# A change to a kernel

A Trainium2 kernel in raw Bass. Each change is traced through the code before it is run; then its result is given, and at the end why.

## The inputs

From the reference program:

~~~python
kernel_name = 'mk_gnn_preln_d4_gnn_r16_e433c6'
~~~

The reference program's inputs, by name, type and shape:

~~~text
x: float32 [6250, 32]
src: int32 [106250]
dst: int32 [106250]
edge_weight: float32 [106250]
L0_gnn_Wq: float32 [32, 32]
L0_gnn_Wk: float32 [32, 32]
L0_gnn_Wv: float32 [32, 32]
L0_gnn_Wo: float32 [32, 32]
L1_gnn_W1: float32 [32, 64]
L1_gnn_b1: float32 [64]
L1_gnn_g1w: float32 [64]
L1_gnn_g1b: float32 [64]
L1_gnn_g1a: float32 [64]
L1_gnn_W2: float32 [64, 64]
L1_gnn_b2: float32 [64]
L1_gnn_g2w: float32 [64]
L1_gnn_g2b: float32 [64]
L1_gnn_g2a: float32 [64]
L1_gnn_W3: float32 [64, 64]
L1_gnn_b3: float32 [64]
L1_gnn_g3w: float32 [64]
L1_gnn_g3b: float32 [64]
L1_gnn_g3a: float32 [64]
L1_gnn_W4: float32 [64, 64]
L1_gnn_b4: float32 [64]
L1_gnn_g4w: float32 [64]
L1_gnn_g4b: float32 [64]
L1_gnn_g4a: float32 [64]
L1_gnn_W5: float32 [64, 32]
L1_gnn_b5: float32 [32]
L1_gnn_g5w: float32 [32]
L1_gnn_g5b: float32 [32]
L1_gnn_g5a: float32 [32]
L2_gnn_W_fc: float32 [64, 32]
L2_gnn_W_attn: float32 [1, 128]
L2_gnn_W_encK: float32 [64, 64]
L2_gnn_b_encK: float32 [64]
L2_gnn_W_p1: float32 [64, 64]
L2_gnn_b_p1: float32 [64]
L2_gnn_W_p2: float32 [64, 64]
L2_gnn_b_p2: float32 [64]
L2_gnn_K_w0: float32 [64, 64]
L2_gnn_K_b0: float32 [64]
L2_gnn_K_w1: float32 [64, 64]
L2_gnn_K_b1: float32 [64]
L2_gnn_K_w2: float32 [64, 64]
L2_gnn_K_b2: float32 [64]
L2_gnn_U_w0: float32 [64, 64]
L2_gnn_U_b0: float32 [64]
L2_gnn_U_w1: float32 [64, 64]
L2_gnn_U_b1: float32 [64]
L2_gnn_U_w2: float32 [64, 64]
L2_gnn_U_b2: float32 [64]
L2_gnn_D: float32 [32, 32]
L3_gnn_W: float32 [64, 32]
L3_gnn_b: float32 [32]
~~~

## The kernel

This version passes the check below. Parts that the changes do not touch are left out, as marked.

~~~python
from contextlib import ExitStack
import concourse.bass as bass
from concourse import mybir
F32, I32, BF16, F16 = mybir.dt.float32, mybir.dt.int32, mybir.dt.bfloat16, mybir.dt.float16
ALU, ACT, AX = mybir.AluOpType, mybir.ActivationFunctionType, mybir.AxisListType
P = 128
N = 6250
NT = 50
NR = P * NT
NS = 49
ALIAS = NS * P
E = 106250
# ... lines 13 to 19 left out
HEADS, DH = 4, 8
# ... lines 21 to 24 left out
HALF, QUARTER = NR // 2, NR // 4
# ... lines 26 to 44 left out
    at, out = 0, {}
# ... lines 46 to 54 left out
    at, out = 0, {}
# ... lines 56 to 60 left out
def build(nc, x_in, src_in, dst_in, src_t_in, w_in, weights_in, vectors_in, out):
    ctx = ExitStack()
    with ctx:
# ... lines 64 to 69 left out
        S = Semaphores()
# ... lines 71 to 96 left out
        norm_cols = sb("norm_cols", [P, 24])
        dis = sb("dis", [P, NT])
# ... lines 99 to 136 left out
        def region(at, n):
            assert at + n <= SIZE
            return arena[:, at:at + n]
        ps = ctx.enter_context(nc.psum_tensor("ps", [P, 8 * 512], F32))
        bank = [ps[:, k * 512:(k + 1) * 512] for k in range(8)]
# ... lines 142 to 144 left out
        def nodes(buf, f):
            return buf[:, 0:NT * f].rearrange("p (t f) -> p t f", f=f)
        def scalars(i):
            return small[:, i * NT:(i + 1) * NT]
        def over(col, f):
            return col.unsqueeze(2).broadcast_to([P, col.shape[1], f])
# ... lines 151 to 156 left out
        def turned(buf, f, at=0):
            return buf[:, at * CJ:(at + f) * CJ].rearrange("p (f j) -> p j f", f=f)
        def by_feature(buf, f, at=0):
# ... lines 160 to 164 left out
        def ready(dve, name):
            dve.drain()
            dve.sem_inc(S["made" if name in MADE else name], 1)
        def await_shown(engine, name):
            engine.wait_ge(S["shown"], SHOWN.index(name) + 1)
        def await_made(engine, name):
            engine.wait_ge(S["made"], MADE.index(name) + 1)
# ... lines 172 to 174 left out
        TB = {n: dram("t_" + n, (NR, f)) for n, f in (("kv", 64), ("q", 32), ("a2", 64), ("ka", 128), ("gk", 32), ("b33", 33))}
        SORTED = dram("sorted", (EP + 2, 3))
        ROW = {n: dram("row_" + n, (NR, 1)) for n in ("dis", "count_d", "count_s", "a_src", "a_dst")}
        SPILL = dram("spill", (P, 6500))
        KEEP = {n: dram("keep_" + n, (P, HALF)) for n in ("k0", "k1")}
        HOT = dram("hot", (P, NR))
        BEFORE = [t for t in range(NT) if t * 23 % NT < 23]
        WEIGHED = dram("weighed_cells", (4 * len(BEFORE) * P, HALF))
        CELLS = {n: dram("cells_" + n, ((DUMP + 13) * PITCH, 1), dt) for n, dt in (("w", F32), ("c", F16))}
        TURNED = dram("cells_turned", (NR, NR), F16)
# ... lines 185 to 216 left out
        HOT_HALF = [region(0, HALF), region(32100, HALF)]
# ... lines 218 to 227 left out
        VROWS, VROWS5 = region(28000, 64)[0:29, :], region(28064, 32)[0:4, :]
        FOLD_I = region(28200, 2 * P).bitcast(I32)
        SEARCH = region(32100, 4 * J)
        SEARCHED = region(35428, J)
        ZERO = region(37092, 2048)
        ZERO16 = ZERO.bitcast(F16)
# ... lines 234 to 244 stand in the diff
        EXPO = {"attend": [region(11200 + b * QUARTER, QUARTER) for b in range(4)],
                "back": [region(9600 + b * QUARTER, QUARTER) for b in range(4)]}
        TANH = {"attend": [region(17600 + b * QUARTER, QUARTER) for b in range(4)],
                "back": [region(19200 + b * QUARTER, QUARTER) for b in range(4)]}
        OTHER = {"attend": [region(32100, HALF), region(37092, HALF)], "back": [region(16000, HALF), region(37092, HALF)]}
        NUM = {"attend": [region(40292, HALF)] * 2, "back": OTHER["back"]}
        X1S, HX, QN = region(25600, 33 * NT), region(27250, 1600), region(28850, 33 * NT)
        AHEAD_TANH = [region(9600 + b * QUARTER, QUARTER) for b in range(2)]
        AHEAD = [region(12800 + b * HALF, HALF) for b in range(3)]
        AHEAD_OTHER = [region(22400 + b * HALF, HALF) for b in range(2)]
        AHEAD_EXP, AHEAD_SQUARE = ps[:, 0:QUARTER], ps[:, 2048:2048 + QUARTER]
        RING = [region(b * HALF, HALF) for b in range(3)] + [region(27250, HALF), region(40292, HALF)]
        KA, A2N = region(19200, 2 * HALF), region(40292, HALF)
        K2 = region(1600, HALF)
        K0, K1 = region(37092, HALF), region(40292, HALF)
        UNIT_AT = {"hsum": 0, "dh1": 0, "mean": 8064}
        UNITS = {n: [region(at + b * QUARTER, QUARTER).bitcast(F16) for b in range(4)] for n, at in UNIT_AT.items()}
        HOT_PART = {"hsum": region(6400, HALF), "mean": region(14464, HALF)}
        PIECES = {"dh1": region(21248, 2400).bitcast(BF16).rearrange("p (t f) -> p t f", f=96)}
        for n, at in (("hsum", 16000), ("mean", 17664)):
            PIECES[n] = region(at, 1600).bitcast(F16).rearrange("p (t f) -> p t f", f=64)
        REST = region(6400, 1600)
        SUMS3 = region(6400, NR)
        SUMS2 = {"hsum": region(9600, HALF), "mean": region(32100, HALF)}
# ... lines 269 to 279 left out
        HD = region(0, 2 * HALF)
        HFM, COUNT64S = region(19200, HALF), region(22400, HALF)
        DFM1, DFM2, DD = region(16000, HALF), region(12800, HALF), region(37092, HALF)
        GK = region(24000, QUARTER)
        DX = [region(37092 + b * 2048, 2048) for b in range(2)]
        DM, DOUT = [region(41188, 2048), region(34148, 2048)], [region(19200, 2048), region(32100, 2048)]
        DMASK = [ps[:, b * 1024:b * 1024 + 32 * CJ] for b in range(2)]
        B33, DHF, GN, YN = region(32100, 33 * NT), region(33750, 1600), region(35428, 33 * NT), region(33750, 33 * NT)
        MASK = ps[:, 0:32 * CJ]
        SPREAD = ps[:, 3072:3072 + 32 * CJ]
        SHRINK = ps[:, 1024:1024 + HEADS * (DH + 1) * CJ]
        EXPS = ps[:, 2304:2304 + HEADS * CJ]
        IOTA_S, COUNTING = ps[:, 2432:2560], ps[:, 2560:2560 + NT]
# ... lines 293 to 299 stand in the diff
        PASSES = ["scores", "umlp", "dsum"]
        TURN = {n: k for k, n in enumerate(PASSES)}
        FREE = {n: TURN[n] * (IT + 1) for n in TURN}
        SCANNED = {n: TURN[n] * (2 * IT + 1) for n in TURN}
        PREPARED = {n: TURN[n] * 2 * IT for n in TURN}
        LOADS = {"scores": 16, "umlp": 32, "dsum": 16}
        LOADED = {"scores": 0, "umlp": 16 * IT, "dsum": 48 * IT}
        CREDIT = 16
        STORED = {n: CREDIT + TURN[n] * 16 * IT for n in TURN}
        FILLS = 9
# ... lines 310 to 315 left out
        DEPTH = {n: d for n, d, _ in PRODUCTS}
        WIDTH = {n: w for n, _, w in PRODUCTS}
        def batches(name):
            n, per = -(-NT // (P // DEPTH[name])), min(4, 512 // WIDTH[name])
            return [(g, min(per, n - g)) for g in range(0, n, per)]
        FIRST, total = {}, 0
# ... lines 322 to 328 stand in the diff
        STEP, total = {}, 0
        for name, n in STEPS:
            STEP[name] = total
            total += n
        TAKES, taken = {}, [0] * TILES
        for layer in range(1, 6):
            TAKES[f"gcn{layer}"] = []
            for t in range(NS + 1):
                TAKES[f"gcn{layer}"].append((t % TILES, taken[t % TILES]))
                taken[t % TILES] += 1
# ... lines 339 to 365 left out
        def w_of(name, copy, rows_in, cols_out):
            a = WAT[name][0] + copy * cols_out
            return weights[copy * rows_in:(copy + 1) * rows_in, a:a + cols_out]
# ... lines 369 to 396 left out
        def product_dve(dve, name, take_out, cols_out):
            k, per = FIRST[name], P // DEPTH[name]
            for i, (g, n) in enumerate(batches(name)):
                dve.wait_ge(S["product"], k + i + 1)
                got = psO[(k + i) % 2][:, 0:n * per * cols_out].rearrange("p (t f) -> p t f", f=cols_out)
                end = min((g + n) * per, NT)
                take_out(slice(g * per, end), got[:, 0:end - g * per, :]).then_inc(S["product_taken"], 1)
# ... lines 404 to 518 left out
        def finish_act(act, name, it, b, f, table, scanned, to):
            act.wait_ge(S["scanned"], it * 2 + (SCANNED[name] + b + 2))
            act.copy(rows(to, f), turned(scanned, f))
            act.drain()
            act.dma_start(chunk(table, it, b), rows(to, f)).then_inc(S[f"stored{b}"], 16)
        def scan(dve, mask, buf, f, kept, at=0, to=None, wide=32, goes_on=None):
            to = buf if to is None else to
# ... lines 526 to 528 left out
            for a in range(0, f, wide):
                n = min(f - a, wide)
                piece = slice((at + a) * CJ, (at + a + n) * CJ)
                dve.tensor_tensor_scan(to[:, piece], mask[:, 0:n * CJ], buf[:, piece], 0.0, ALU.mult, ALU.add)
            dve.drain()
            return dve.tensor_copy(kept[:, at:at + f], by_feature(to, f, at)[:, :, CJ - 1])
# ... lines 535 to 561 left out
        def ends_pool(pool, name, o, f, to):
# ... lines 563 to 569 left out
            for t in range(NT):
                fetch(pool, to[:, t * f:(t + 1) * f], R[f], o.end[:, t:t + 1]).then_inc(S["ends"], 16)
        def tiles_sp(sp, name):
            for t, (b, n) in enumerate(TAKES[name]):
                if n:
                    sp.wait_ge(S[f"tile_done{b}"], n)
                source = tile_rows("w", t)[:, 0, 0:NR] if t < NS else HOT
# ... lines 577 to 582 stand in the diff
            size = 458 if f == 64 else 400
            def add(tile, rows_of, first, last):
                for k in range(-(-width // size)):
                    at, m = k * size, min(size, width - k * size)
                    for g in range(groups):
# ... lines 588 to 602 stand in the diff
            dve.tensor_copy(carry[P - f:P, 0:P], beyond(f)[0]).then_inc(S["beyond_out"], 1)
            dve.wait_ge(S["beyond_turned"], layer)
            dve.tensor_copy(spread_carry[:, 0:f], beyond(f)[1]).then_inc(S["beyond_out"], 1)
        def await_dense(engine, name):
            b, n = TAKES[name][-1]
            engine.wait_ge(S[f"tile_done{b}"], n + 1)
        def counts_layer_pe(pe, name, source):
            pe.wait_ge(S["fm_taken"], STEP[name])
            pe.wait_ge(S["sums_read"], 2)
            for k in range(8):
                a = slice(64 * (k // 4), 64 * (k // 4) + 64)
                for h in range(2):
                    at = QUARTER * h + 400 * (k % 4)
                    last = pe.matmul(bank[k][64 * h:64 * h + 64, 0:400], WK[a], source[a, at:at + 400],
                                     start=True, stop=True, skip_group_check=True)
                last.then_inc(S["fm_made"], 1)
        def layer_pe(pe, name, weight, rows_in, source, came=None, after=None):
            for k in range(8):
                if came is not None:
                    pe.wait_ge(S[came], k % 4 + 1)
                pe.wait_ge(S["fm_taken"], STEP[name] if after is None else STEP[after] + k + 1)
                for h in range(2):
                    copy = h if rows_in == 64 else 2 * h + k // 4
                    at = 400 * (k if rows_in == 64 else k % 4)
                    a = slice(copy * rows_in, (copy + 1) * rows_in)
                    last = pe.matmul(bank[k][64 * h:64 * h + 64, 0:400], weight(copy), source[a, at:at + 400],
                                     start=True, stop=True, skip_group_check=True)
                last.then_inc(S["fm_made"], 1)
        groups_done = [0]
        def to_nodes_pe(pe, name, source, rows_in, f, weight, banks, more=()):
            pe.wait_ge(S["fm_taken"], STEP[name])
            per = 512 // f
            def pieces_of(t, depth):
                if depth == 96:
                    return [(slice(0, P), slice(0, 96), slice(t * P, t * P + P), 0)]
                if depth == "halves":
                    base, within = t * P // HALF * QUARTER, t * P % HALF
                    g, at = within // QUARTER, within % QUARTER
                    n = min(P, QUARTER - at)
                    out = [(slice(0, n), slice(64 * g, 64 * g + 64), slice(base + at, base + at + n), g)]
                    if n < P:
                        out.append((slice(n, P), slice(64, P), slice(base, base + P - n), 1))
                    return out
                width = NR * depth // P
                g, at = t * P // width, t * P % width
                n = min(P, width - at)
                out = [(slice(0, n), slice(g * depth, (g + 1) * depth), slice(at, at + n), g)]
                if n < P:
                    out.append((slice(n, P), slice((g + 1) * depth, (g + 2) * depth), slice(0, P - n), g + 1))
                return out
            group = 0
            for t in range(NT):
                to = banks[t // per][:, t % per * f:(t % per + 1) * f]
                for rows_out, a, at, g in pieces_of(t, rows_in):
                    if g != group and t % per:
                        last.then_inc(S["group_done"], 1)
                        groups_done[0] += 1
                        pe.wait_ge(S["group_done"], groups_done[0])
                    group = g
                    last = pe.matmul(to[rows_out], source[a, at], weight(g), start=True, stop=not more, skip_group_check=True)
                for k, (other, depth, other_weight) in enumerate(more):
                    for rows_out, a, at, g in pieces_of(t, depth):
                        last = pe.matmul(to[rows_out], other[a, at], other_weight(g), start=False, stop=k == len(more) - 1,
                                         skip_group_check=True)
                if t % per == per - 1 or t == NT - 1:
                    last.then_inc(S["fm_made"], 1)
        def gradient_pe(pe, source, weight, first):
            if not first:
                pe.wait_ge(S["fm_taken"], STEP["dhf"])
            for t in range(NT):
                to = bank[4 + t // 16][:, t % 16 * 32:t % 16 * 32 + 32]
# ... lines 674 to 684 left out
                elif t % 16 == 15 or t == NT - 1:
                    last.then_inc(S["fm_made"], 1)
        def to_features_pe(pe, name, source, banks):
            for k in range(7):
                pe.wait_ge(S["fm_taken"], STEP[name] + max(0, k + 1 - banks))
# ... lines 690 to 693 left out
                last.then_inc(S["fm_made"], 1)
# ... lines 695 to 697 left out
        def node_banks(name, f, banks, first=0, height=NT):
            per = 512 // f
            for k in range(-(-height // per)):
                n = min(per, height - k * per)
                yield (STEP[name] + k + 1, slice(first + k * per, first + k * per + n),
                       banks[k][:, 0:n * f].rearrange("p (t f) -> p t f", f=f))
# ... lines 704 to 721 left out
        def units_sp(sp, name):
            for i, which, t, n, b, at in UNIT_TAKES[name]:
                if name != "dh1" and t == 0:
                    if HOTS[name] + i > 0:
                        sp.wait_ge(S["hot_done"], HOTS[name] + i)
                    sp.dma_start(HOT_PART[name], HOT[:, which * HALF:(which + 1) * HALF]).then_inc(S["hot_part"], 16)
# ... lines 728 to 859 left out
        def weigh_act(act, name, own):
# ... lines 861 to 863 left out
            for k, used, b, _, phase, t, h in pieces(name, (0, 1)):
# ... lines 865 to 867 left out
                if name == "attend" and k == 1:
                    await_made(act, "alias_spread")
# ... lines 870 to 897 left out
        def weigh_pe(pe, name, own, phase):
            made = {(t, h): (k, b) for k, _, b, _, _, t, h in pieces(name, (phase,))}
            j, height = PHASES[name].index(phase), HEIGHT[name]
            for t in range(height):
                if t == NS and phase == 0:
                    pe.wait_ge(S["alias_whole"], 48)
                for h in range(2):
                    if (t, h) in made:
                        k, b = made[t, h]
                        pe.wait_ge(S["weighed"], k + 1)
                        sum_piece(pe, own, t, h, (EXPO[name][b], TANH[name][b]), t == height - 1).then_inc(S["weights_used"], 1)
                    else:
                        p, n = RING_TAKES[sum(reads_of(i) for i in range(j * NT + t)) + h]
                        pe.wait_ge(came(p), 16 * (n + 1))
                        sum_piece(pe, own, t, h, (RING[p][:, 0:QUARTER], RING[p][:, QUARTER:HALF]), t == height - 1).then_inc(gone(p), 1)
# ... lines 913 to 927 left out
        def ahead_act(act):
# ... lines 929 to 937 left out
            for i in range(len(todo)):
                act.drain()
                act.wait_ge(S["weighed"], base + max(0, 2 * i - 1))
                act.activation(AHEAD_EXP, AHEAD_TANH[i % 2], ACT.Exp, scale=0.5, bias=half[:]).then_inc(S["weights_made"], 1)
# ... lines 942 to 963 left out
        def ahead_sp(sp):
            base = 4 * NS
            todo = list(ahead())
            def load(j):
# ... lines 968 to 970 left out
                sp.dma_start(PART[p], TURNED[t * P:(t + 1) * P, phase * HALF:(phase + 1) * HALF], max_dma_last_dim=1600).then_inc(S[f"part{p}"], 16)
# ... lines 972 to 988 left out
        def numerators_pe(pe, name, phase):
            base = 16 * ("attend", "back").index(name) + 8 * PHASES[name].index(phase)
            for kind in range(2):
                a = slice(64 * kind, 64 * kind + 33)
                pe.wait_ge(S["sums_taken"], base + (2 if kind == 0 else 8))
                for r in range(NT // 2):
# ... lines 995 to 998 left out
                    if r % 15 == 14 or r == NT // 2 - 1:
                        last.then_inc(S["fm_made"], 1)
        def back_sp(sp, reads):
            read = [(k, h) for k in range(2 * NT) for h in range(reads_of(k))]
            for i in reads:
# ... lines 1004 to 1012 left out
                to = RING[p] if t in BEFORE else RING[p][:, 0:QUARTER].bitcast(F16)
                sp.dma_start(to, source, max_dma_last_dim=1600).then_inc(came(p), 16)
        def halves_sp(sp):
            c_rows = CELLS["c"][0:NR * PITCH, :].rearrange("(r c) o -> r (c o)", c=PITCH)
            waited = 0
            for k in range(2 * NS):
# ... lines 1019 to 1022 left out
                sp.dma_start(PART[b], tile_rows("c", t)[:, 0, phase * HALF:(phase + 1) * HALF], max_dma_last_dim=1600).then_inc(S[f"part{b}"], 16)
                if k == NS + 2:
                    edges_sp(sp)
                if k == NS + 8:
                    await_made(sp, "edges_made")
                    sp.dma_start(HOT_READ, HOT[:, 0:HALF]).then_inc(S["hot_part"], 16)
# ... lines 1029 to 1033 left out
        def turn_sp(sp, c_rows, u):
# ... lines 1035 to 1039 left out
            sp.dma_start_transpose(TT[u % 2], c_rows[half_at:half_at + HALF, t * P:(t + 1) * P]).then_inc(S[f"turn_read{u % 2}"], 16)
        def turned_sp(sp, u):
            t, half_at = u // 2, u % 2 * HALF
            sp.wait_ge(S[f"turn_read{u % 2}"], 16 * (u // 2 + 1))
            sp.dma_start(TURNED[t * P:(t + 1) * P, half_at:half_at + HALF], TT[u % 2]).then_inc(S[f"turn_kept{u % 2}"], 16)
# ... lines 1045 to 1070 left out
        def count_dve(dve, it, b):
            for u in range(8):
# ... lines 1073 to 1078 left out
                dve.tensor_tensor(hi.rearrange("p (c q) -> p c q", q=NT + 1)[:, :, 0:NT],
                                  IOTA_S[:, 0:NT].unsqueeze(1).broadcast_to([P, GROUP, NT]),
                                  over(hi_q[:, at], NT), ALU.is_equal).then_inc(S["count_hot"], 1)
# ... lines 1082 to 1112 left out
        def starts_pe(pe):
            await_made(pe, "count_made")
# ... lines 1115 to 1120 left out
        def rank_dve(dve):
            with dve.Fori(0, IT) as it:
                for k in range(16):
# ... lines 1124 to 1131 left out
                    dve.tensor_tensor(hi.rearrange("p (c q) -> p c q", q=NT + 1)[:, :, 0:NT],
                                      IOTA[:, 0:NT].unsqueeze(1).broadcast_to([P, GROUP, NT]),
                                      over(hi_q[:, at], NT), ALU.is_equal).then_inc(S["rank_hot"], 1)
# ... lines 1135 to 1144 left out
        def rank_pe(pe):
# ... lines 1146 to 1166 left out
            with pe.Fori(0, IT) as it:
                for k in range(16):
# ... lines 1169 to 1177 left out
                    for i in range(GROUP):
                        to = bank[5 + k % 2][:, i * (NT + 1):(i + 1) * (NT + 1)]
# ... lines 1180 to 1293 left out
        def hot_dve(dve):
            target = norm_cols[:, 18:19]
            for t in range(NT):
                to = HOT_HALF[t * P // HALF][:, t * P % HALF:t * P % HALF + P]
                dve.tensor_scalar(to, digits[:], float(t * P), target, ALU.add, ALU.is_equal)
# ... lines 1299 to 1305 left out
        def norm_dve(dve, layer, f, banks, width, size, other, fm):
            for k in range(-(-width // size)):
                at, m = k * size, min(size, width - k * size)
                dve.scalar_tensor_tensor(fm[:, at:at + m], banks[k][:, 0:m], 1.0, other[:, at:at + m], ALU.mult, ALU.mult,
                                         accum_out=norm_cols[:, 8 + k:9 + k])
        def norm_finish_dve(dve, layer, f, n_sums, fm, vecs):
            b, gw, gb, ga, c = vecs
            dve.drain()
            dve.tensor_reduce(c(0), norm_cols[:, 8:8 + n_sums], AX.X, ALU.add)
# ... lines 1315 to 1322 left out
            dve.scalar_tensor_tensor(OWN[:, 0:fm.shape[1]], fm, c(3), fm, ALU.subtract, ALU.mult, accum_out=c(0))
# ... lines 1324 to 1339 left out
            ready(dve, "norm_made")
        def norm_pe(pe, layer, f):
            for k in (2 * layer - 1, 2 * layer):
                pe.wait_ge(S["part_sum"], k)
                pe.matmul(bank[7][:, 0:1], fold[f][:], norm_cols[:, 0:1], start=True, stop=True, skip_group_check=True).then_inc(S["node_sum"], 1)
        def norm_act(act, layer, fm, relu=True):
# ... lines 1346 to 1353 stand in the diff
        def scores_ends_dve(dve):
            top, both, shifts = sums[:, 0:4], sums[:, 4:8], sums[:, 8:20]
            scale = lambda i: over(sums[:, 20 + 4 * i:24 + 4 * i], DH + 1)
            heads = lambda a: a.rearrange("p (h k) -> p h k", h=HEADS)
            for b in range(2):
                dve.wait_ge(S[f"stored{b}"], STORED["scores"] + 16 * IT)
# ... lines 1360 to 1378 left out
            dve.tensor_tensor(heads(carry[:, LEFT]), heads(carry[:, LEFT]), scale(0), ALU.mult)
            ready(dve, "carry_scaled")
            dve.wait_ge(S["crossed"], 1)
            dve.tensor_tensor(heads(joined[:, LEFT]), heads(joined[:, LEFT]), scale(1), ALU.mult)
            dve.tensor_tensor(heads(T[:, 0:HK]), heads(bank[3][:, LEFT]), scale(2), ALU.mult)
# ... lines 1384 to 1396 left out
        def _(dve):
# ... lines 1398 to 1414 left out
            dve.sem_inc(S["made"], 1)
# ... lines 1416 to 1492 left out
            dve.wait_ge(S["filled"], 16 * FILLS)
# ... lines 1494 to 1497 left out
            for it in range(IT):
                for b in range(2):
# ... lines 1500 to 1543 left out
                    dve.tensor_tensor(left.rearrange("p (h k j) -> p j h k", h=HEADS, k=DH + 1)[:, :, :, 0:DH],
                                      rows(G[b], 64)[:, :, 32:64].rearrange("p j (h d) -> p j h d", d=DH),
                                      EXPS.rearrange("p (h j) -> p j h", h=HEADS).unsqueeze(3).broadcast_to([P, CJ, HEADS, DH]),
                                      ALU.mult).then_inc(S[f"free{b}"], 1)
                    dve.drain()
                    dve.tensor_tensor(parts(SHRINK), heads(step).unsqueeze(2).broadcast_to([P, HEADS, DH + 1, CJ]),
                                      MASK[:, 0:CJ].unsqueeze(1).unsqueeze(1).broadcast_to([P, HEADS, DH + 1, CJ]), ALU.mult)
                    dve.tensor_tensor(carried.rearrange("p (h k) -> p h k", h=HEADS), carry[:, LEFT].rearrange("p (h k) -> p h k", h=HEADS),
                                      over(side[b][:, 0:HEADS], DH + 1), ALU.mult)
# ... lines 1553 to 1563 left out
            ends = nodes(ENDS41, 41)
# ... lines 1565 to 1570 left out
            attn = nodes(ATTN, 32)
            sums_of = ends[:, :, HEADS:40].rearrange("p t (h k) -> p t h k", h=HEADS)
            den = nodes(DEN, 4)
# ... lines 1574 to 1577 left out
            dve.tensor_tensor(attn.rearrange("p t (h d) -> p t h d", d=DH), sums_of[:, :, :, 0:DH],
                              den.unsqueeze(3).broadcast_to([P, NT, HEADS, DH]), ALU.mult)
# ... lines 1580 to 1584 left out
            dve.tensor_tensor(dis[:], scalars(2), scalars(3), ALU.mult)
            dve.drain()
            dve.tensor_scalar(dis[:, NS - 1:NS], dis[:, NS - 1:NS], real[:], None, ALU.mult)
            dve.memset(dis[:, NS:NT], 0.0)
            ready(dve, "dis_made")
            product_dve(dve, "Wo", plain(nodes(TMP2, 32)), 32)
            x, h = nodes(XRES, 32), nodes(HN2, 32)
            dve.drain()
            dve.tensor_tensor(x, x, nodes(TMP2, 32), ALU.add)
            dve.drain()
            norm_relu(dve, 2, h, x, nodes(TMP2, 32))
            dve.tensor_tensor(nodes(OWN, 32), h, over(dis[:], 32), ALU.mult)
            ready(dve, "own_made")
            dve.wait_ge(S["hot_kept"], 32)
# ... lines 1599 to 1604 stand in the diff
                if layer == 1:
                    for k in range(4):
                        dve.tensor_tensor(OWN[:, 400 * k:400 * k + 400], bank[4 + k][:, 0:400], DIS32[:, 400 * k:400 * k + 400],
                                          ALU.mult).then_inc(S["agg_taken"], 1)
                    for k in range(8):
                        dve.wait_ge(S["fm_made"], STEP["W1"] + k + 1)
                        dve.tensor_scalar(FM[:, 400 * k:400 * k + 400], bank[k][:, 0:400], 1.0, 0.0, ALU.mult, ALU.add,
                                          accum_out=norm_cols[:, 8 + k:9 + k]).then_inc(S["fm_taken"], 1)
                    norm_finish_dve(dve, 1, 64, 8, FM, norm_vectors(1))
                elif layer < 5:
                    norm_dve(dve, layer, 64, bank[0:7], HALF, 458, DIS64, FM)
                    norm_finish_dve(dve, layer, 64, 7, FM, norm_vectors(layer))
                else:
# ... lines 1618 to 1627 stand in the diff
                dve.tensor_tensor(x[:, t, :], x[:, t, :], got, ALU.add).then_inc(S["fm_taken"], 1)
            dve.drain()
            norm_relu(dve, 8, h[:, :, 0:32], x, nodes(FM, 32))
            dve.memset(h[:, :, 32], 1.0)
            for vec, to in ((FC_S, a_src), (FC_D, a_dst)):
                dve.tensor_tensor(nodes(FM, 32), h[:, :, 0:32], vec.unsqueeze(1).broadcast_to([P, NT, 32]), ALU.mult)
                dve.drain()
                dve.tensor_reduce(to[:], nodes(FM, 32), AX.X, ALU.add)
# ... lines 1636 to 1638 left out
            ready(dve, "x1_made")
            await_shown(dve, "a_dst_turned")
            dve.tensor_copy(last_row[0:NT], bank[6][0:NT, 0:P])
            ready(dve, "a_dst_row")
            dve.wait_ge(S["alias_whole"], 16)
            dve.tensor_scalar(joined[:], ident[:], a_dst[:, NS:NT], None, ALU.mult)
            ready(dve, "alias_diag")
            await_shown(dve, "alias_row")
            dve.wait_ge(S["other1"], 16)
            dve.tensor_copy(OTHER["attend"][1][:, HALF - P:HALF], bank[7][:, 0:P])
            ready(dve, "alias_spread")
            hx, qn = nodes(HX, 32), QN.rearrange("p (t f) -> p t f", f=33)
            for phase in PHASES["attend"]:
# ... lines 1652 to 1656 left out
                for made, t, got in node_banks(f"attend{phase}0", 33, bank, NT // 2 * phase, NT // 2):
                    dve.wait_ge(S["fm_made"], made)
                    dve.tensor_scalar(rden[:, t], got[:, :, 32], 0.5, None, ALU.max)
# ... lines 1660 to 1662 left out
                    dve.tensor_tensor(hx[:, t, :], got[:, :, 0:32], over(rden[:, t], 32), ALU.mult).then_inc(S["fm_taken"], 1)
                for made, t, got in node_banks(f"attend{phase}1", 33, bank[4:8], NT // 2 * phase, NT // 2):
                    dve.wait_ge(S["fm_made"], made)
                    dve.tensor_copy(qn[:, t, :], got).then_inc(S["fm_taken"], 1)
                if phase == 1:
                    edges_dve(dve)
            ready(dve, "A_in")
            ready(dve, "hx_made")
# ... lines 1671 to 1673 left out
            a2 = nodes(A2N, 64)
            def split_a(t, got):
                dve.tensor_copy(a2[:, t, :], got[:, :, 64:P])
                return dve.tensor_tensor(both[:, t, 64:P], got[:, :, 0:64],
                                         A_BIAS.unsqueeze(1).broadcast_to([P, got.shape[1], 64]), ALU.add)
# ... lines 1679 to 1685 left out
            for k in range(8):
                at = slice(400 * k, 400 * k + 400)
                dve.wait_ge(S["fm_made"], STEP["K0"] + k + 1)
                dve.scalar_tensor_tensor(K0[:, at], K0[:, at], K_COUNT, bank[k][:, 0:400], ALU.mult, ALU.add).then_inc(S["k0_summed"], 1)
            for made, t, got in node_banks("KW", 64, bank):
                dve.wait_ge(S["fm_made"], made)
                dve.tensor_copy(both[:, t, 0:64], got).then_inc(S["fm_taken"], 1)
# ... lines 1693 to 1753 left out
            for name, fm in (("H", HFM), ("D", DFM1)):
                for k in range(7):
                    dve.wait_ge(S["fm_made"], STEP[name] + k + 1)
                    to, got = by_feature_of(fm, k, 7)
                    dve.tensor_copy(to, got).then_inc(S["fm_taken"], 1)
# ... lines 1759 to 1761 left out
            for k in range(8):
                at = slice(400 * k, 400 * k + 400)
                dve.wait_ge(S["fm_made"], STEP["dK"] + k + 1)
                dve.tensor_tensor(HFM[:, at], bank[k][:, 0:400], COUNT64S[:, at], ALU.add).then_inc(S["fm_taken"], 1)
            for k in range(8):
                at = slice(400 * k, 400 * k + 400)
                dve.wait_ge(S["fm_made"], STEP["dK2"] + k + 1)
                dve.scalar_tensor_tensor(HFM[:, at], K1[:, at], 0.0, bank[k][:, 0:400], ALU.is_gt, ALU.mult).then_inc(S["fm_taken"], 1)
# ... lines 1770 to 1773 left out
            for k in range(8):
                at = slice(400 * k, 400 * k + 400)
                dve.wait_ge(S["fm_made"], STEP["dK1"] + k + 1)
                dve.tensor_tensor(HFM[:, at], K0[:, at], bank[k][:, 0:400], ALU.mult).then_inc(S["fm_taken"], 1)
            for made, t, got in node_banks("GK", 32, bank):
                dve.wait_ge(S["fm_made"], made)
                dve.tensor_copy(nodes(GK, 32)[:, t, :], got).then_inc(S["fm_taken"], 1)
# ... lines 1781 to 1809 left out
            for k in range(7):
                dve.wait_ge(S["fm_made"], STEP["DD"] + k + 1)
                to, got = by_feature_of(DFM2, k, 4)
                dve.tensor_copy(to, got).then_inc(S["fm_taken"], 1)
            dhf = nodes(DHF, 32)
            for made, t, got in node_banks("dhf", 32, bank[4:8]):
                dve.wait_ge(S["fm_made"], made)
                dve.tensor_copy(dhf[:, t, :], got).then_inc(S["fm_taken"], 1)
# ... lines 1818 to 1836 left out
            for phase in PHASES["back"]:
                weigh_dve(dve, "back", phase)
                numerators_dve(dve, "back", phase)
                for k, to in ((0, yn), (1, gn)):
                    for made, t, got in node_banks(f"back{phase}{k}", 33, bank[4 * k:4 * k + 4], NT // 2 * phase, NT // 2):
                        dve.wait_ge(S["fm_made"], made)
                        dve.tensor_copy(to[:, t, :], got).then_inc(S["fm_taken"], 1)
# ... lines 1844 to 1888 left out
            for made, t, got in node_banks("mean", 32, bank):
                dve.wait_ge(S["fm_made"], made)
                dve.tensor_tensor(cat[:, t, 32:64], got, over(scalars(4)[:, t], 32), ALU.mult).then_inc(S["fm_taken"], 1)
# ... lines 1892 to 1900 left out
        def _(act):
# ... lines 1902 to 1927 left out
            for k in range(8):
                at = slice(400 * k, 400 * k + 400)
                act.wait_ge(S["k0_summed"], k + 1)
                act.activation(K0[:, at], K0[:, at], ACT.Tanh, bias=vec_cols[:, 23:24]).then_inc(S["fm_taken"], 1)
            act.wait_ge(S["tables_kept"], 16 * 3)
            for k in range(8):
                at = slice(400 * k, 400 * k + 400)
                act.wait_ge(S["fm_made"], STEP["K1"] + k + 1)
                act.activation(K1[:, at], bank[k][:, 0:400], ACT.Relu, bias=vec_cols[:, 24:25]).then_inc(S["fm_taken"], 1)
            for k in range(8):
                at = slice(400 * k, 400 * k + 400)
                act.wait_ge(S["fm_made"], STEP["K2"] + k + 1)
                act.activation(K2[:, at], bank[k][:, 0:400], ACT.Identity, bias=vec_cols[:, 25:26]).then_inc(S["fm_taken"], 1)
# ... lines 1941 to 1951 left out
            def up_act(k):
# ... lines 1953 to 1956 left out
                for u in range(UG):
# ... lines 1958 to 1960 left out
                    act.activation(turned(UM[k % 2], 64)[:, 8 * u:8 * u + 8, :],
                                   psO[u % 2].rearrange("p (j f) -> p j f", f=64), ACT.Relu).then_inc(S["umlp_relu"], 1)
# ... lines 1963 to 2026 left out
        def _(pe):
# ... lines 2028 to 2042 left out
            square = lambda name: w_of(name, 0, 64, 64)
            fc = w_of("fc", 0, 64, 32)
# ... lines 2045 to 2059 left out
            for k in range(2):
                pe.matmul(bank[4][:, 64 + 32 * k:96 + 32 * k], vec_cols[0:64, 18 + k:19 + k].broadcast_to([64, P]), fc, start=True,
                          stop=True, skip_group_check=True)
            pe.matmul(bank[4][:, P:P + 64], sums[0:64, 200:201].broadcast_to([64, P]), square("U0_T"), start=True, stop=True,
                      skip_group_check=True).then_inc(S["shown"], 1)
            count_pe(pe)
            scores_ends_pe(pe)
            product_pe(pe, "Wo", weights[:, WAT["Wo"][0]:WAT["Wo"][0] + P], ATTN)
            starts_pe(pe)
# ... lines 2069 to 2086 stand in the diff
            await_made(pe, "alias_diag")
            pe.matmul(bank[7][:, 0:P], ones[:], joined[:], start=True, stop=True, skip_group_check=True).then_inc(S["shown"], 1)
            await_made(pe, "alias_spread")
            for phase in PHASES["attend"]:
                pe.wait_ge(S["fm_taken"], STEP[f"attend{phase}0"])
                weigh_pe(pe, "attend", X1S.rearrange("p (t f) -> p t f", f=33), phase)
# ... lines 2093 to 2103 left out
            layer_pe(pe, "K1", lambda c: w_of("K1_T", c, 64, 64), 64, K0, after="K0")
            layer_pe(pe, "K2", lambda c: w_of("K2_T", c, 64, 64), 64, K1, after="K1")
            to_nodes_pe(pe, "KW", K2, 64, 64, lambda c: w_of("U2", c, 64, 64), bank)
            up, down = WAT["U1_T"][0], WAT["U1"][0]
            pe.wait_ge(S["fm_taken"], STEP["KW"] + 7)
# ... lines 2109 to 2114 left out
            def up_pe(k):
                n = 2 * UG * k
                for u in range(UG + 1):
# ... lines 2118 to 2125 left out
                    pe.matmul(psO[v % 2].rearrange("p (j f) -> p j f", f=64), ones_bf[:],
                              bias_parts[:].unsqueeze(1).broadcast_to([P, 8, 64]),
# ... lines 2128 to 2171 left out
            for phase in PHASES["back"]:
                pe.wait_ge(S["fm_taken"], STEP[f"back{phase}0"])
# ... lines 2174 to 2181 left out
        def _(pool):
# ... lines 2183 to 2193 left out
            pool.wait_ge(S["filled"], 16 * FILLS)
# ... lines 2195 to 2207 left out
            pool.wait_ge(S["zeroed"], 16 * (NS + 1))
# ... lines 2209 to 2212 left out
            pool.wait_ge(S["zeroed"], 16 * (NS + 1 + NT))
# ... lines 2214 to 2222 left out
            for c in range(52):
                if c == XK_AT:
                    pool.wait_ge(S["order_built"], 2)
                    await_made(pool, "ka_made")
                    pool.wait_ge(S["filled"], 16 * (FILLS + 52))
# ... lines 2228 to 2266 left out
        def _(sp):
# ... lines 2268 to 2279 left out
            sp.dma_start(vec_rows[:, 0:P], vectors_in[0:1, u_b0:u_b0 + P].broadcast_to([P, P])).then_inc(S["weights"], 16)
            sp.dma_start(vec_rows[:, P:P + 32], vectors_in[0:1, l3_b:l3_b + 32].broadcast_to([P, 32])).then_inc(S["weights"], 16)
            sp.dma_start(nodes(XRES, 32), by_node(x_in)).then_inc(S["weights"], 16)
            await_made(sp, "zeros")
            keys_sp(sp, OD)
            sp.dma_start(XQ[0:EP, :].rearrange("(p k c) f -> p k (c f)", p=P, k=13),
                         ZERO.unsqueeze(1).broadcast_to([P, 13, 2048])).then_inc(S["filled"], 16)
            for f in R:
                sp.dma_start(R[f][EP:EP + P, :], ZERO[:, 0:f]).then_inc(S["filled"], 16)
                sp.dma_start(R[f][EP + P:EP + P + 1, :], ZERO[0:1, 0:f]).then_inc(S["filled"], 16)
            for r in (0, EP + 1):
                sp.dma_start(SORTED[r:r + 1, :], side[0][0:1, 0:3]).then_inc(S["filled"], 16)
            await_made(sp, "kvq_made")
            for name, source, f in (("kv", KV, 64), ("q", Q, 32)):
                sp.dma_start(by_node(TB[name]), nodes(source, f)).then_inc(S["tables_kept"], 16)
# ... lines 2295 to 2300 left out
            def diagonal_sp(sp):
                diagonal = CELLS["w"][0:NS * P * (PITCH + 1), :].rearrange("(t p c) o -> p t (c o)", p=P, t=NS)[:, :, 0]
                sp.dma_start(diagonal, ones[:, 0:NS], allow_slow_non_contiguous=True).then_inc(S["zeroed"], 16)
            def fill_w(t):
                sp.dma_start(tile_rows("w", t)[:, 0, 0:NR].rearrange("p (k c) -> p k c", c=640),
                             ZERO[:, 0:640].unsqueeze(1).broadcast_to([P, 10, 640])).then_inc(S["zeroed"], 16)
            def fill_c(t):
                sp.dma_start(tile_rows("c", t)[:, 0, 0:NR].rearrange("p (k c) -> p k c", c=1280),
                             ZERO16[:, 0:1280].unsqueeze(1).broadcast_to([P, 5, 1280])).then_inc(S["zeroed"], 16)
            for step in range(2 * IT):
                it, b = step // 2, step % 2
                sp.wait_ge(S[f"free{b}"], FREE["scores"] + it + 1)
                at = slice(step * CJ, step * CJ + CJ)
# ... lines 2314 to 2317 left out
                if step == NS // 3 + 1:
                    sp.wait_ge(S["zeroed"], 16 * NS)
                    diagonal_sp(sp)
            await_made(sp, "hot_made")
            for k in range(2):
                sp.dma_start(HOT[:, k * HALF:(k + 1) * HALF], HOT_HALF[k]).then_inc(S["hot_kept"], 16)
            await_made(sp, "dis_made")
            sp.dma_start(row_of("dis"), dis[:], allow_slow_non_contiguous=True).then_inc(S["rows_kept"], 16)
            sp.wait_ge(S["rows_kept"], 16 * 2)
            def broadcast(to, name, groups, done):
                width, size = NR // groups, P // groups
                for g in range(groups):
                    sp.dma_start(to[g * size:(g + 1) * size, :], ROW[name][g * width:(g + 1) * width, :].rearrange("n o -> o n").broadcast_to([size, width])).then_inc(S[done], 16)
            broadcast(DIS64, "dis", 2, "rows_read")
            broadcast(DIS32, "dis", 4, "rows_read")
            await_made(sp, "starts_made")
            sp.dma_start(row_of("count_s"), counted, allow_slow_non_contiguous=True).then_inc(S["rows_kept"], 16)
            sp.wait_ge(S["zeroed"], 16 * (NS + 1))
            sp.wait_ge(S["filled"], 16 * FILLS)
            for step in range(52):
                if step:
                    sp.wait_ge(S["places_made"], GROUP * step + 1)
                if step < NT:
                    fill_c(step)
# ... lines 2342 to 2347 stand in the diff
            sp.dma_start(ROW["a_dst"].rearrange("(t p) o -> t (p o)", p=P), last_row[0:NT, :]).then_inc(S["rows_kept"], 16)
            sp.wait_ge(S["rows_kept"], 16 * 4)
            sp.wait_ge(S["cells_c"], 16 * J)
            sp.wait_ge(S["filled"], 16 * (FILLS + 52))
            def others(row, to):
                for phase in range(2):
                    sp.dma_start(to[phase], ROW[row][phase * HALF:(phase + 1) * HALF, :].rearrange("n o -> o n").broadcast_to([P, HALF])).then_inc(S[f"other{phase}"], 16)
            others("a_dst", OTHER["attend"])
            sp.dma_start(HOT_READ, HOT[:, HALF:NR]).then_inc(S["hot_part"], 16)
# ... lines 2357 to 2360 left out
            sp.dma_start(by_node(TB["a2"]), nodes(A2N, 64)).then_inc(S["tables_kept"], 16)
# ... lines 2362 to 2365 left out
            sp.wait_ge(S["fm_taken"], STEP["K2"] + 8)
# ... lines 2367 to 2369 left out
            sp.dma_start(by_node(TB["ka"]), nodes(KA, P)).then_inc(S["tables_kept"], 16)
# ... lines 2371 to 2373 left out
            for step in range(2 * IT):
# ... lines 2375 to 2377 left out
                at = slice(step * CJ, step * CJ + CJ)
# ... lines 2379 to 2391 left out
            for name, to in (("k0", K0), ("k1", K1)):
                sp.dma_start(to, KEEP[name]).then_inc(S["rows_read"], 16)
            sp.wait_ge(S["fm_taken"], STEP["dK"])
            await_made(sp, "gk_made")
            sp.dma_start(by_node(TB["gk"]), nodes(GK, 32)).then_inc(S["tables_kept"], 16)
# ... lines 2397 to 2401 left out
            sp.dma_start(by_node(TB["b33"]), nodes(B33, 33)).then_inc(S["tables_kept"], 16)
# ... lines 2403 to 2406 left out
            sp.wait_ge(S["fm_taken"], STEP["mean"])
# ... lines 2408 to 2437 left out
        at, size = places[name]
# ... lines 2439 to 2448 left out
~~~

## The check

Each version is built for the chip and then run in the instruction-level simulator with its race detector on. The run must end, and the outputs must be finite and agree with the reference within bounds. A version can fail by a data race, a semaphore race, a deadlock, NaN or inf, wrong values, a read of memory that it has not written, or a refusal by the build. The simulator fills memory that was never written with NaN and refuses most reads of bytes that still belong to an earlier tile.

## Change 1, to the kernel above

~~~diff
--- before.py
+++ after.py
@@ -234,11 +234,13 @@
         ENDS41, ATTN, TMP2, HN2, DEN = (region(a, n) for a, n in ((4096, 2050), (6146, 1664), (7810, 1664), (9474, 1664), (11138, 200)))
         E3 = region(4800, 3 * (J + 2))
         dst_s, at_d = (region(35428 + k * J, J).bitcast(I32) for k in range(2))
-        TILES = 3
-        TILE = [region(b * NR, NR) for b in range(TILES)]
+        TILES = 4
+        TILE = [region(at, NR) for at in (0, NR, 2 * NR, 32100)]
         OWN, FM = region(19200, HALF), region(22400, HALF)
         DIS64, DIS32 = region(25600, HALF), region(28800, QUARTER)
         XRES = region(30500, 1600)
+        BLOCKS = region(38500, 448)
+        BLOCK = {layer: BLOCKS[:, (layer - 2) * P:(layer - 2) * P + (P if layer < 5 else 64)] for layer in range(2, 6)}
         PART = [region(b * QUARTER, QUARTER).bitcast(F16) for b in range(3)]
         HOT_READ = region(4800, HALF)
         TT = [region(8000 + b * QUARTER, QUARTER).bitcast(F16) for b in range(2)]
@@ -293,7 +295,7 @@
         IOTA = bank[7][:, 0:P]
         MADE = ["zeros", "order_key", "kvq_in", "kvq_made", "upto_made", "digits_made", "chain_made", "folds_made", "iota_kept",
                 "w_cells_made", "join_shifts", "carry_scaled", "hot_made", "degree", "Wo_in", "dis_made", "own_made",
-                "count_made", "starts_made", "x1_made", "a_dst_row", "alias_diag", "alias_spread", "edges_made", "A_in", "hx_made",
+                "count_made", "starts_made", "blocks_made", "x1_made", "a_dst_row", "alias_diag", "alias_spread", "edges_made", "A_in", "hx_made",
                 "hx_split", "a_made", "ka_made", "hd_made", "gk_made", "gk_split", "gk_whole", "dh_made", "dd_made", "b_made",
                 "shift_made", "D_T_in", "h3_made", "h3_split", "mean_taken", "L3_in", "result"]
         SHOWN = ["before_turned", "cols_turned", "folded", "maxima_crossed", "count_summed", "a_dst_turned", "alias_row"]
@@ -322,7 +324,9 @@
         for name, _, _ in PRODUCTS:
             FIRST[name] = total
             total += len(batches(name))
-        STEPS = [("W1", 8), ("nm2", 7), ("nm3", 7), ("nm4", 7), ("nm5", 4), ("x2", 4),
+        PAIRS = NT // 2
+        PAIRED = -(-PAIRS // 4)
+        STEPS = [("W1", 8), ("nm2", PAIRED), ("nm3", PAIRED), ("nm4", PAIRED), ("nm5", PAIRED), ("x2", 4),
                  ("attend10", 2), ("attend11", 2), ("attend00", 2), ("attend01", 2),
                  ("K0", 8), ("K1", 8), ("K2", 8), ("KW", 7), ("H", 7), ("D", 7), ("dK", 8), ("dK2", 8), ("dK1", 8), ("GK", 4),
                  ("DD", 7), ("dhf", 4), ("back00", 2), ("back01", 2), ("back10", 2), ("back11", 2), ("mean", 4)]
@@ -577,6 +581,34 @@
                 sp.dma_start(TILE[b], source, max_dma_last_dim=NR).then_inc(S[f"tile{b}"], 16)
         def beyond(f):
             return (bank[6][64:P, 324:324 + P], bank[7][:, 64:64 + f]) if f == 64 else (bank[7][96:P, 272:272 + P], bank[3][:, 64:64 + f])
+        def paired_bank(layer):
+            return bank[7] if layer < 5 else bank[0]
+        def paired_pe(pe, layer, f, i):
+            name, to = f"nm{layer}", paired_bank(layer)
+            pe.wait_ge(S["fm_taken"], STEP[name] + i)
+            for r in range(4 * i, min(4 * i + 4, PAIRS)):
+                last = pe.matmul(to[:, r % 4 * 2 * f:r % 4 * 2 * f + 2 * f], FM[:, r * P:(r + 1) * P], BLOCK[layer],
+                                 start=True, stop=True, skip_group_check=True)
+            last.then_inc(S["fm_made"], 1)
+        def paired_dve(dve, layer, f):
+            own = OWN[:, 0:NT * f].rearrange("p (h t f) -> p t h f", h=2, f=f)
+            scale = dis[:].rearrange("p (h t) -> p t h", h=2)
+            for i in range(PAIRED):
+                n = min(4, PAIRS - 4 * i)
+                at = slice(4 * i, 4 * i + n)
+                got = paired_bank(layer)[:, 0:n * 2 * f].rearrange("p (t h f) -> p t h f", h=2, f=f)
+                dve.wait_ge(S["fm_made"], STEP[f"nm{layer}"] + i + 1)
+                dve.tensor_tensor(own[:, at], got, scale[:, at].unsqueeze(3).broadcast_to([P, n, 2, f]), ALU.mult).then_inc(S["fm_taken"], 1)
+        def blocks_dve(dve):
+            dve.wait_ge(S["zeroed"], 16 * (NS + 1 + NT))
+            dve.wait_ge(S["filled"], 16 * (FILLS + 52))
+            dve.memset(BLOCKS, 0.0)
+            dve.drain()
+            for layer in range(2, 6):
+                g = GCN[layer]
+                for c in range(2):
+                    dve.tensor_copy(BLOCK[layer][64 * c:64 * c + 64, g * c:g * c + g], w_of(f"L1_W{layer}", c, 64, g))
+            ready(dve, "blocks_made")
         def dense_pe(pe, name, own, f):
             groups, base = P // f, 0 if f == 64 else 4
             width = NR // groups
@@ -588,15 +620,24 @@
                         mm = pe.matmul(bank[base + k][g * f:(g + 1) * f, 0:m], rows_of, tile[:, g * width + at:g * width + at + m],
                                        start=first, stop=last, skip_group_check=True)
                 return mm
+            layer = int(name[3:])
+            if layer > 1:
+                pe.wait_ge(S["normed"], 2 * (layer - 2) + 1)
+                paired_pe(pe, layer, f, 0)
+                pe.wait_ge(S["normed"], 2 * (layer - 1))
             for t, (b, n) in enumerate(TAKES[name]):
+                if layer > 1 and t < PAIRS and t % 4 == 0:
+                    pe.wait_ge(S["fm_taken"], STEP[f"nm{layer}"] + t // 4 + 1)
                 if t == NS:
-                    merges = int(name[3:])
+                    merges = layer
                     pe.wait_ge(S["beyond_out"], 2 * merges - 1)
                     pe.matmul(beyond(f)[1], carry[P - f:P, 0:P], ident[P - f:P, P - f:P], start=True, stop=True,
                               skip_group_check=True).then_inc(S["beyond_turned"], 1)
                     pe.wait_ge(S["beyond_out"], 2 * merges)
                 pe.wait_ge(S[f"tile{b}"], 16 * (n + 1))
                 add(TILE[b], own[:, t, :] if t < NS else spread_carry[:, 0:f], t == 0, t >= NS - 1).then_inc(S[f"tile_done{b}"], 1)
+                if layer > 1 and t + 1 < PAIRED:
+                    paired_pe(pe, layer, f, t + 1)
         def beyond_dve(dve, layer, f):
             b, n = TAKES[f"gcn{layer}"][NS - 1]
             dve.wait_ge(S[f"tile_done{b}"], n + 1)
@@ -1346,8 +1387,9 @@
             act.wait_ge(S["variance"], layer + 2)
             act.activation(norm_cols[:, 6:7], norm_cols[:, 5:6], ACT.Sqrt).then_inc(S["deviation"], 1)
             act.wait_ge(S["norm_made"], layer)
-            act.activation(fm, fm, ACT.Relu if relu else ACT.Identity, scale=norm_cols[:, 6:7],
-                           bias=norm_cols[:, 7:8]).then_inc(S["normed"], 1)
+            for at in (slice(0, 512), slice(512, HALF)) if relu else (slice(0, QUARTER),):
+                act.activation(fm[:, at], fm[:, at], ACT.Relu if relu else ACT.Identity, scale=norm_cols[:, 6:7],
+                               bias=norm_cols[:, 7:8]).then_inc(S["normed"], 1)
         HK = HEADS * (DH + 1)
         LEFT, SUM_W41 = slice(HEADS, HEADS + HK), slice(HEADS + HK, HEADS + HK + 1)
         GCN = {1: 32, 2: 64, 3: 64, 4: 64, 5: 32}
@@ -1599,6 +1641,7 @@
             starts_dve(dve)
             rank_dve(dve)
             dve.wait_ge(S["rows_read"], 16 * 6)
+            blocks_dve(dve)
             for layer, f in GCN.items():
                 beyond_dve(dve, layer, f)
                 await_dense(dve, f"gcn{layer}")
@@ -1618,10 +1661,7 @@
                     norm_dve(dve, 5, 32, bank[4:8], QUARTER, 400, DIS32, FM)
                     norm_finish_dve(dve, 5, 32, 4, FM[:, 0:QUARTER], norm_vectors(5))
                 if layer < 5:
-                    name, g = f"nm{layer + 1}", GCN[layer + 1]
-                    for made, t, got in node_banks(name, g, bank):
-                        dve.wait_ge(S["fm_made"], made)
-                        dve.tensor_tensor(nodes(OWN, g)[:, t, :], got, over(dis[:, t], g), ALU.mult).then_inc(S["fm_taken"], 1)
+                    paired_dve(dve, layer + 1, GCN[layer + 1])
             x, h = nodes(XRES, 32), X1S.rearrange("p (t f) -> p t f", f=33)
             for made, t, got in node_banks("x2", 32, bank):
                 dve.wait_ge(S["fm_made"], made)
@@ -2069,18 +2109,12 @@
             rank_pe(pe)
             small_ident = lambda g: ident[32 * g:32 * g + 32, 32 * g:32 * g + 32]
             for layer, f in GCN.items():
-                if layer == 1:
-                    await_made(pe, "own_made")
-                else:
-                    pe.wait_ge(S["fm_taken"], STEP[f"nm{layer}"] + (4 if layer == 5 else 7))
+                await_made(pe, "own_made" if layer == 1 else "blocks_made")
                 dense_pe(pe, f"gcn{layer}", nodes(OWN, f), f)
                 if layer == 1:
                     layer_pe(pe, "W1", lambda c: w_of("L1_W1", c, 32, 64), 32, OWN, came="agg_taken")
                 norm_pe(pe, layer, 32 if layer == 5 else 64)
-                pe.wait_ge(S["normed"], layer)
-                if layer < 5:
-                    name, g = f"L1_W{layer + 1}", GCN[layer + 1]
-                    to_nodes_pe(pe, f"nm{layer + 1}", FM, 64, g, lambda c: w_of(name, c, 64, g), bank)
+            pe.wait_ge(S["normed"], 9)
             to_nodes_pe(pe, "x2", FM[:, 0:QUARTER], 32, 32, small_ident, bank)
             await_made(pe, "x1_made")
             pe.transpose(bank[6][0:NT, 0:P], a_dst[:], ident[:]).then_inc(S["shown"], 1)
@@ -2342,6 +2376,8 @@
                 sp.dma_start(XK[0:EP, :].rearrange("(p k c) f -> p k (c f)", p=P, k=52)[:, step, :], ZERO).then_inc(S["filled"], 16)
             sp.wait_ge(S["cells_w"], 16 * J)
             sp.wait_ge(S["places_made"], 16 * IT + 2)
+            sp.wait_ge(S["zeroed"], 16 * (NS + 1 + NT))
+            sp.wait_ge(S["filled"], 16 * (FILLS + 52))
             for layer in range(1, 6):
                 tiles_sp(sp, f"gcn{layer}")
             await_made(sp, "a_dst_row")
~~~

### Trace

1. The diff, hunk by hunk.
 - `TILES` goes from 3 to 4. `TILE` gains columns 32100..38500. `BLOCKS` takes 38500..38948 and `BLOCK[2..5]` are its slices.
 - `MADE` gains "blocks_made" after "starts_made".
 - `STEPS`: nm2..nm5 get `PAIRED` steps each.
 - New helpers: `paired_pe`, `paired_dve`, `blocks_dve` (bank 7 or bank 0, `fm_made`, `fm_taken`).
 - `dense_pe` waits on `normed` and `fm_taken` and interleaves `paired_pe`.
 - `norm_act` splits the activation at column 512.
 - DVE calls `blocks_dve` and `paired_dve`.
 - PE loses `to_nodes_pe` for the nm steps and the per-layer `normed` wait, and waits `normed` 9 before x2.
 - SP gains waits on `zeroed` and `filled` before the tiles.

2. Layout. NR = 6400, HALF = 3200, P = 128, so one group of 64 partitions holds 3200/128 = 25 node tiles. Partition group h, columns r*128.. of `FM` is tile 25h+r. `FM[:, r*P:(r+1)*P]` is the stationary [128,128] operand and `BLOCK` is [128, 2f] with `w_of(..., c, 64, g)` at rows 64c and columns g*c. Output column h*f+j is therefore tile 25h+r times W. Both copies of W are read at their own partitions, as the removed `to_nodes_pe` did. Off-diagonal blocks are zero by the memset, and `dve.drain()` precedes the copies. `own` as "(h t f) -> p t h f" puts this at tile 25h+r, and `scale` indexes `dis` by h*25+t. The values agree. For layer 5, 2f = 64 and `BLOCK[5]` is 384..448, exactly the end of `BLOCKS`.

3. Sizes. PAIRS = 25, PAIRED = 7. Groups 0..5 have 4 pairs and group 6 has 1. Four pairs of 128 columns fill 512 fp32, one bank; in layer 5, four of 64 fill 256. The DVE operands have three free dims, with one PSUM input. These are legal.

4. `normed` counts. Layers 1..4 add 2 each and layer 5 adds 1. Layer 2: group 0 waits for 1, needing `FM` columns 0..511, which are exactly the first slice; then 2. Layer 5 waits 7, then 8. Final wait is 9 = 8+1. All increments come from ACT, whose queue the Trainium skill (TensorE page) calls strict FIFO. While ACT writes 512.., PE reads only 0..511. Could PE read past that? Group 1 is issued only after the wait for 2.

5. `fm_taken` by hand, layer 2 with STEP = 8. Group 0 waits 8 (W1 all taken). t=0 waits 9, which DVE gives after group 0. After the t=0 tile, group 1 waits 9 and is issued. t=4 waits 10, for group 1. Group 6 is issued after t=5. t=24 waits 8+7 = 15. Tiles 25..49 were made in the same seven groups, so they are complete. No wait asks for a group not yet issued, so there is no cycle here. For DVE, `paired_dve` runs fully before the next `beyond_dve`, and beyond is needed only at t=49.

6. PSUM. For f=64, dense takes banks 0..6 (ceil(3200/458) = 7), and bank 7 holds the pairs. `beyond(64)[1]` in bank 7 is written at t=49, after `fm_taken` 15 was met at t=24. `norm_pe` writes bank 7 column 0; its readers precede `norm_made`, hence `normed`. Layer 5 dense takes banks 4..7, pairs bank 0, beyond bank 3. Could `start=True` in the pairs clear dense bits? The skill's PSUM page confines the clear to one bank × quadrants, and the banks differ. Dense t=0 no longer waits for all nm steps, but those no longer use its banks; what banks 0..6 held earlier was read by DVE before `norm_made`.

7. OWN and FM. `norm_finish_dve` uses OWN as scratch and ends with `ready`, whose drain precedes `paired_dve`. PE's dense reads of the previous OWN end at `await_dense`, and its W1 reads of OWN in layer 1 at DVE's `fm_made` waits. FM is next written after `await_dense`, which follows all paired matmuls. Both are closed.

8. `made` order. DVE makes own_made, then count_made, starts_made (in `starts_dve`), rank, then blocks_made, then x1_made. The list has the same order. PE waits "blocks_made" from layer 2 on; layer 1 needs only own_made.

9. Does `blocks_dve` deadlock? It waits for `zeroed` 16*(NS+1+NT) and `filled` 16*(FILLS+52). SP issues the last of those in the 52-step loop, gated by `places_made` up to GROUP*51+1, before its `cells_w` wait. Rank is finished on DVE by then. GROUP = 4 and IT = 13 fit the layout, giving 205 against a final 210. It does not depend on anything after `blocks_dve` in the printed lines.

10. Tile 3 region, 32100..38500. `ZERO` is 37092..39140; its readers are the fills, and SP now waits for both totals before the first tile. `BLOCKS` overlaps ZERO too, and DVE waits for the same totals. `HOT_HALF[1]` is 32100..35300: DVE waits `hot_kept` 32 before rank, and SP waits `places_made` from rank. SEARCH and SEARCHED belong to the ordering before that. `dst_s, at_d` cover 35428..37092: are they alive during the GCN layers? They stand beside `E3`, which starts at 4800, inside the old tile 0, and HOT_READ over it waits for "edges_made". This points to `edges_dve`, after attend phase 1, as their maker. The source and indices of the `cells_c` scatters, still in flight under the layers, stand in left-out lines; nothing printed places them here.

11. After the layers, `others` writes 32100.. and 37092.. only after "a_dst_row", which follows all dense work and every read of BLOCK. The x2 product waits `normed` 9 and `fm_taken` at its new STEP; banks 0..3 are free. `S[...]` for tile3 and tile_done3 comes from `Semaphores()`, whose lines are left out, but other names are formed the same way.

12. No fault follows from the printed lines. The riskiest new access is the tile 3 load over 32100..38500, closed for ZERO by the two added SP waits and for the hot data by `hot_kept` and `places_made`. The remaining risk is an unseen reader in that region, which would be a data race. The forecast is a pass.

Verdict before the run: it passes the check (chance of passing: 77 in 100).

### Result

The version passed the check. It also gave the right result on a Trainium2 chip.

## Why change 1 passed

A near version failed with a data race:

~~~text
PsumBankConflict: PSUM bank conflict (core 0): DVE READ(ps) and the earlier PE WRITE(ps) both use PSUM bank 7, partitions 0-31, and nothing orders them: the earlier instruction is PE instruction #6775 and engine DVE is only synchronized with PE instructions through #6773.
Prior Instruction I-14618 :  PE Matmult out=[dt.float32@ps_set+3968:[[4096, 128], [1, 128]]] in=[dt.float32@arena_set+38500:[[44000, 128], [1, 128]], dt.float32@arena_set+22784:[[44000, 128], [1, 128]]] start_tensor_calc=True stop_tensor_calc=True tile_size=(128, 128) tile_position=(0, 0)  update:S[fm_made]++1
[cut]
~~~

From that version to this one:

~~~diff
--- before.py
+++ after.py
@@ -326,5 +326,5 @@
             total += len(batches(name))
         PAIRS = NT // 2
-        PAIRED = -(-PAIRS // 2)
+        PAIRED = -(-PAIRS // 4)
         STEPS = [("W1", 8), ("nm2", PAIRED), ("nm3", PAIRED), ("nm4", PAIRED), ("nm5", PAIRED), ("x2", 4),
                  ("attend10", 2), ("attend11", 2), ("attend00", 2), ("attend01", 2),
@@ -582,12 +582,11 @@
         def beyond(f):
             return (bank[6][64:P, 324:324 + P], bank[7][:, 64:64 + f]) if f == 64 else (bank[7][96:P, 272:272 + P], bank[3][:, 64:64 + f])
-        def paired_bank(layer, i):
-            to = bank[7] if layer < 5 else bank[0]
-            return to[:, i % 2 * 256:i % 2 * 256 + 256]
+        def paired_bank(layer):
+            return bank[7] if layer < 5 else bank[0]
         def paired_pe(pe, layer, f, i):
-            name, to = f"nm{layer}", paired_bank(layer, i)
-            pe.wait_ge(S["fm_taken"], STEP[name] + max(0, i - 1))
-            for r in range(2 * i, min(2 * i + 2, PAIRS)):
-                last = pe.matmul(to[:, r % 2 * 2 * f:r % 2 * 2 * f + 2 * f], FM[:, r * P:(r + 1) * P], BLOCK[layer],
+            name, to = f"nm{layer}", paired_bank(layer)
+            pe.wait_ge(S["fm_taken"], STEP[name] + i)
+            for r in range(4 * i, min(4 * i + 4, PAIRS)):
+                last = pe.matmul(to[:, r % 4 * 2 * f:r % 4 * 2 * f + 2 * f], FM[:, r * P:(r + 1) * P], BLOCK[layer],
                                  start=True, stop=True, skip_group_check=True)
             last.then_inc(S["fm_made"], 1)
@@ -596,7 +595,7 @@
             scale = dis[:].rearrange("p (h t) -> p t h", h=2)
             for i in range(PAIRED):
-                n = min(2, PAIRS - 2 * i)
-                at = slice(2 * i, 2 * i + n)
-                got = paired_bank(layer, i)[:, 0:n * 2 * f].rearrange("p (t h f) -> p t h f", h=2, f=f)
+                n = min(4, PAIRS - 4 * i)
+                at = slice(4 * i, 4 * i + n)
+                got = paired_bank(layer)[:, 0:n * 2 * f].rearrange("p (t h f) -> p t h f", h=2, f=f)
                 dve.wait_ge(S["fm_made"], STEP[f"nm{layer}"] + i + 1)
                 dve.tensor_tensor(own[:, at], got, scale[:, at].unsqueeze(3).broadcast_to([P, n, 2, f]), ALU.mult).then_inc(S["fm_taken"], 1)
@@ -625,10 +624,9 @@
             if layer > 1:
                 pe.wait_ge(S["normed"], 2 * (layer - 2) + 1)
-                for i in range(2):
-                    paired_pe(pe, layer, f, i)
+                paired_pe(pe, layer, f, 0)
                 pe.wait_ge(S["normed"], 2 * (layer - 1))
             for t, (b, n) in enumerate(TAKES[name]):
-                if layer > 1 and t < PAIRS and t % 2 == 0:
-                    pe.wait_ge(S["fm_taken"], STEP[f"nm{layer}"] + t // 2 + 1)
+                if layer > 1 and t < PAIRS and t % 4 == 0:
+                    pe.wait_ge(S["fm_taken"], STEP[f"nm{layer}"] + t // 4 + 1)
                 if t == NS:
                     merges = layer
@@ -639,6 +637,6 @@
                 pe.wait_ge(S[f"tile{b}"], 16 * (n + 1))
                 add(TILE[b], own[:, t, :] if t < NS else spread_carry[:, 0:f], t == 0, t >= NS - 1).then_inc(S[f"tile_done{b}"], 1)
-                if layer > 1 and t + 2 < PAIRED:
-                    paired_pe(pe, layer, f, t + 2)
+                if layer > 1 and t + 1 < PAIRED:
+                    paired_pe(pe, layer, f, t + 1)
         def beyond_dve(dve, layer, f):
             b, n = TAKES[f"gcn{layer}"][NS - 1]
~~~

The easiest place to break was the single staging bank that PE fills and DVE empties, `paired_bank(layer)`, which is bank 7 for layers 2 to 4 and bank 0 for layer 5. Group i+1 overwrites the columns of group i and shares its bank. The line that keeps this right is `pe.wait_ge(S["fm_taken"], STEP[name] + i)`: group i is written only after DVE has taken i groups. DVE reads group i only after `fm_made` reaches `STEP + i + 1`. So PE and DVE strictly alternate in the bank.

The near version split the bank into two halves of 256 columns and waited `STEP[name] + max(0, i - 1)`. PE could then write group i in one half while DVE read group i-1 in the other. The addresses are disjoint, but the message reports exactly this: a DVE READ and a PE WRITE in "PSUM bank 7, partitions 0-31", with nothing ordering them. The Trainium skill's PSUM page states the rule: guard by bank × quadrant, not by address. The printed matmul writes at column 3968 = 7·512 + 384 from `FM` column 22784 − 22400 = 384, which is r = 3, the second matmul of group 1. DVE's read is therefore likely that of group 0.

The dense sums use banks 0 to 6 (f = 64) or 4 to 7 (layer 5), so they stay clear of the staging bank.

The trace in hindsight. The forecast was right. Step 5 decided it by counts, with step 6 placing the banks, but neither asked whether PE and DVE meet in the staging bank. Step 5 tested `fm_taken` for cycles, values and completeness, and step 6 tested only the clearing of bits and the other users of the bank. The alternation given by `STEP[name] + i` was quoted nowhere, and step 12 named the tile 3 load as riskiest instead. 

Steps 9 and 10 rested on left-out lines: `GROUP` and `IT`, the maker of `dst_s, at_d`, and the sources of the `cells_c` scatters. The result settles the doubt over an unseen reader in 32100..38500, for the simulator's race detector.

To carry over. When products are staged through one PSUM bank between PE and another engine, check that each write waits for the read of the group just before it; separate column halves of one bank do not make double buffering safe.
